# A change to a kernel

A Trainium2 kernel in raw Bass. Each change is traced through the code before it is run; then its result is given, and at the end why.

## The inputs

From the reference program:

~~~python
kernel_name = 'mk_flamingo_gated_d1_seqx_r4_21a56a'
~~~

The reference program's inputs, by name, type and shape:

~~~text
x: float32 [2, 1024, 256]
ctx_1024: float32 [2, 77, 256]
g_xattn: float32 [1]
g_ffn: float32 [1]
L0_xattn_Wq: float32 [256, 1024]
L0_xattn_Wkv: float32 [256, 2048]
L0_xattn_Wo: float32 [1024, 256]
L0_xattn_null_kv: float32 [2, 64]
L0_xattn_q_scale: float32 [64]
L0_xattn_k_scale: float32 [64]
L0_xattn_ln_in_g: float32 [256]
L0_xattn_ln_in_b: float32 [256]
L0_xattn_ln_ctx_g: float32 [256]
L0_xattn_ln_ctx_b: float32 [256]
L0_xattn_ln_out_g: float32 [256]
L0_xattn_ln_out_b: float32 [256]
L0_ffn_Wm: float32 [3072, 256]
L0_ffn_Wp: float32 [256, 3072]
L0_ffn_Wc1: float32 [64, 256]
L0_ffn_Wc2: float32 [3072, 64]
~~~

## The kernel

This version passes the check below. Parts that the changes do not touch are left out, as marked.

~~~python
from contextlib import ExitStack
import concourse.bass as bass
from concourse import mybir
F32 = mybir.dt.float32
F32R = mybir.dt.float32r
I32 = mybir.dt.int32
ALU = mybir.AluOpType
ACT = mybir.ActivationFunctionType
AX = mybir.AxisListType
P = 128
HEADS, HD = 16, 64
SCALE = 8.0
LN_EPS = 1e-5
NORM_EPS = 1e-12
R = 0.7
RSQRT_GUESS = float(0x5F3759DF)
SPREAD = 64
class Chain:
    def __init__(self, eng, sem):
        self.eng, self.sem, self.n = eng, sem, 0
    def put(self, instruction):
        self.n += 1
        instruction.then_inc(self.sem, 1)
    def do(self, instruction):
        self.put(instruction)
        self.eng.wait_ge(self.sem, self.n)
# ... lines 27 to 34 left out
def flamingo_block(nc, x, ctx_in, g_xattn, g_ffn, Wq, Wkv, Wo, null_kv, q_scale, k_scale,
                   ln_in_g, ln_in_b, ln_ctx_g, ln_ctx_b, ln_out_g, ln_out_b,
                   WmT, WpT, Wc1T, Wc2T, WqT, out):
    B, N, D = x.shape
    J = ctx_in.shape[1]
    KEYS = J + 1
    PACK = HEADS * KEYS
# ... lines 42 to 44 left out
    TILES = B * N // P
    TPB = TILES // B
    CT = 4
    CW = CT * P
    CH = TILES // CT
    CPB = CH // B
    DK = D // P
    FULL = WmT.shape[1]
    ITER = FULL // 3
    FT = ITER // P
    FTF = FULL // P
    HID = Wc1T.shape[1]
# ... lines 57 to 61 left out
    NEW_MAX = R * ITER * B
# ... lines 63 to 67 left out
    with es:
# ... lines 69 to 86 left out
        ident = place("ident", [P, P], F32)
        ones_b = place("ones_b", [P, P], F32)
        small = place("small", [P, SMALL], F32)
        part_i = place("part_i", [P, 1], I32)
        flag = place("flag", [1, 1], I32)
# ... lines 92 to 95 left out
        rT = place("rT", [HID, P], F32)
# ... lines 97 to 131 left out
        wm_raw = place("wm_raw", [P, DK, ITER], F32)
        wp_raw = place("wp_raw", [P, FT, D], F32)
# ... lines 134 to 147 left out
        Wmh = place("Wmh", [P, DK, ITER], F32R, o_a)
        Wml = place("Wml", [P, DK, ITER], F32R, o_a + DK * ITER * 4)
        assert 2 * DK * ITER * 4 <= 2 * AB
# ... lines 151 to 167 left out
        w_c2 = place("w_c2", [HID, FULL], F32, o_e)
        over = place("over", [P, FULL], F32, o_e + FULL * 4)
        assert 2 * FULL * 4 <= o_raw - o_e
        ck = place("ck", [P, FULL], F32, o_xn1)
        assert FULL * 4 <= QC * XN
        ps = es.enter_context(nc.psum_tensor("ps", [P, 8, 512], F32))
# ... lines 174 to 177 left out
        BC = (3, 4)
# ... lines 179 to 183 left out
        def cols(name, n):
            col[name] = slice(used[0], used[0] + n)
            used[0] += n
            return small[:, col[name]]
        XG = [(0, 4), (4, 8), (8, 12), (12, 16)]
        RG = [(0, 4), (4, 8), (8, 12), (12, 16)]
        gates = cols("gates", 2)
        tg = cols("tg", 2)
        par = cols("par", 14)
# ... lines 193 to 196 left out
        qk = cols("qk", 1)
        st_x = cols("st_x", 6 * (TILES - CT)).rearrange("p (k s) -> p k s", k=TILES - CT)
        mv_x = cols("mv_x", 2 * (TILES - CT)).rearrange("p (k s) -> p k s", k=TILES - CT)
        vr_x = cols("vr_x", 2 * (TILES - CT)).rearrange("p (s k) -> p s k", s=2)
        rs_all = cols("rs_all", B + TILES)
        nb_all = cols("nb_all", B + TILES)
        rs_x, nb_x = rs_all[:, B:], nb_all[:, B:]
        st_n = cols("st_n", 18).rearrange("p (n s) -> p n s", n=3)
        mv_n = cols("mv_n", 12).rearrange("p (q n s) -> p q n s", q=2, n=3)
        var_n = cols("var_n", 6).rearrange("p (q n) -> p q n", q=2)
        rs_n = cols("rs_n", 3 * (TILES + 3)).rearrange("p (t n) -> p t n", n=3)
        nb_n = cols("nb_n", 3 * (TILES + 3)).rearrange("p (t n) -> p t n", n=3)
        rt_n = cols("rt_n", 6).rearrange("p (q n) -> p q n", q=2)
        rs_f, nb_f = (a[:, 3:, 2] for a in (rs_n, nb_n))
        ss = cols("ss", TILES * HEADS)
        rq = cols("rq", TILES * HEADS)
        rqt = cols("rqt", CT * HEADS)
        den = cols("den", 2 * HEADS).rearrange("p (a h) -> p a h", a=2)
        rden = cols("rden", 2 * HEADS).rearrange("p (a h) -> p a h", a=2)
        kss = cols("kss", B * HEADS)[0:KEYS]
# ... lines 217 to 226 stand in the diff
            nbytes = 4
            for s in shape[1:]:
                nbytes *= s
            nbytes = (nbytes + 31) // 32 * 32
            g_at[0] += nbytes
            assert g_at[0] <= o_end, name
            return place(name, shape, dt, g_at[0] - nbytes)
        TOK = CH * CW
        gx = later("gx", [P, DK, TOK])
        gn = later("gn", [P, DK, TOK])
        ghm = later("ghm", [P, CH, CW])
        gwm = later("gwm", [P, DK, P])
        gwp = later("gwp", [P, D])
        grow = later("grow", [P, FULL])
        gtmp = later("gtmp", [P, FULL])
        geq = later("geq", [P, FULL])
        gidx = later("gidx", [P, FULL])
        gidx_i = later("gidx_i", [P, FULL], I32)
# ... lines 245 to 259 left out
        y_out = [sem(f"y_out{c}") for c in range(CH)]
# ... lines 261 to 263 left out
        pool_chain, dve_chain, act_chain = sem("pool_chain"), sem("dve_chain"), sem("act_chain")
# ... lines 265 to 268 left out
        pe_q, squared, ss_ready, rq_max, rq_guess, rq_ready = map(
            sem, ("pe_q", "squared", "ss_ready", "rq_max", "rq_guess", "rq_ready"))
# ... lines 271 to 277 left out
        filled, pe_par, z_first = sem("filled"), sem("pe_par"), sem("z_first")
        wm_hi, wm_lo, wp_hi, wp_lo = map(sem, ("wm_hi", "wm_lo", "wp_hi", "wp_lo"))
        zf_ready, pe_cT, xc_hi, xc_lo = map(sem, ("zf_ready", "pe_cT", "xc_hi", "xc_lo"))
        pe_h, h_hi, h_lo, pe_y, y_ready = map(sem, ("pe_h", "h_hi", "h_lo", "pe_y", "y_ready"))
# ... lines 282 to 287 left out
        search_pe, search_dve, ck_copied, flag_ready = map(
            sem, ("search_pe", "search_dve", "ck_copied", "flag_ready"))
        g_w, g_h, g_relu, g_y, g_add, g_small, g_pe, g_copy, g_iota, g_out, g_sum, g_z, g_turn = map(
            sem, ("g_w", "g_h", "g_relu", "g_y", "g_add", "g_small", "g_pe", "g_copy", "g_iota", "g_out", "g_sum",
# ... lines 292 to 295 left out
        g_out2 = [sem(f"g_out{c}") for c in range(CH)]
# ... lines 297 to 315 left out
        def kb_block(b, g, s):
            return KB[HD * s:HD * s + HD, b, 4 * g:4 * g + 4, KEYS * s:KEYS * s + KEYS]
# ... lines 318 to 320 left out
        def general_dve(dve):
# ... lines 322 to 326 left out
            dve.wait_ge(g_iota, 3)
# ... lines 328 to 334 left out
            for t in range(TILES):
                dve.tensor_scalar(z[:, 0, :], resid[:, t, :], rs_f[:, t:t + 1], nb_f[:, t:t + 1],
                                  ALU.mult, ALU.add).then_inc(g_z, 1)
# ... lines 338 to 343 left out
            dve.sem_inc(g_y, CH)
            dve.sem_inc(g_relu, CH)
            dve.sem_inc(g_add, CH)
            K = 24 + 4 * B * FTF
            with dve.Fori(0, 3) as s:
                at = [2]
                def do(ins):
                    at[0] += 1
                    ins.then_inc(g_sum, 1)
                    dve.wait_ge(g_sum, s * K + at[0])
                do(dve.memset(gn[:, :, :], 0.0))
                dve.memset(gs[:, 30:31], 0.0)
                with dve.Fori(0, FTF) as j:
                    n0 = CH * (s * FTF + j)
                    for c in range(CH):
                        dve.wait_ge(g_y, n0 + CH + c + 1)
# ... lines 360 to 362 left out
                        dve.tensor_tensor(dst, dst, src, ALU.add).then_inc(g_add, 1)
                dve.wait_ge(g_add, CH * (s * FTF + FTF) + CH)
                do(dve.tensor_reduce(gp, gn[:, :, :].rearrange("p k (b t) -> p (k b) t", b=B), AX.X, ALU.add))
                dve.tensor_scalar(gp, gp, 1.0 / N, None, ALU.mult).then_inc(g_small, 1)
# ... lines 367 to 371 left out
                for b in range(B):
# ... lines 373 to 376 left out
                    with dve.Fori(0, FTF) as j:
# ... lines 378 to 381 left out
                        link(dve.tensor_scalar(gtmp[:, :], grow[:, :], mine, None, ALU.is_gt, ALU.add,
                                               accum_out=gs[:, 16:17]), 1)
# ... lines 384 to 406 left out
            for t in range(TILES):
# ... lines 408 to 410 left out
                dve.scalar_tensor_tensor(gout[:, t // CT % 2, t % CT, :], ps[:, t % 2, 0:D], tg[:, 1:2],
                                         resid[:, t, :], ALU.mult, ALU.add).then_inc(g_out, 1)
        @block.sync
        def _(sp):
# ... lines 415 to 438 left out
            sp.dma_start(wp_raw[:, :, :], wp_v[:, 0:FT, :]).then_inc(wm_in, 16)
            sp.dma_start(wm_raw[:, :, :], wm_v[:, :, 0:ITER]).then_inc(wm_in, 16)
            sp.wait_ge(pe_vw, TILES)
            sp.dma_start(w_c2[:, :], Wc2T).then_inc(wc_in, 16)
# ... lines 443 to 454 left out
            sp.wait_ge(flag_ready, 1)
            go = sp.value_load(flag[0:1, 0:1])
            with sp.If(go > 0):
                with sp.Fori(0, 3) as s:
                    with sp.Fori(0, FTF) as j:
                        sp.wait_ge(g_y, CH * (s * FTF + j) + CH)
# ... lines 461 to 470 left out
        def _(pool):
# ... lines 472 to 475 left out
            with nc.allow_non_contiguous_dma(reason="the null key for every head"):
                for b in range(B):
                    pool.dma_start(kn[J:KEYS, b, :].rearrange("o (h d) -> o h d", h=HEADS),
                                   null_kv[0:1, :].unsqueeze(1).to_broadcast([1, HEADS, HD])).then_inc(nullk_in, 16)
# ... lines 480 to 493 left out
            def add_attention(s):
# ... lines 495 to 499 left out
                pool.tensor_tensor(resid[:, s, :], resid[:, s, :], u[:, s % 2, :],
                                   ALU.add).then_inc(x1_ready, 1)
# ... lines 502 to 510 left out
            pool.iota(part_i[:, :], pattern=[[0, 1]], base=0, channel_multiplier=1).then_inc(g_iota, 1)
# ... lines 512 to 531 left out
            for t in range(9, TILES):
                pool.wait_ge(y_scaled, t - 8)
                pool.tensor_tensor(yo[:, t // CT % 2, t % CT, :], yo[:, t // CT % 2, t % CT, :], resid[:, t, :],
                                   ALU.add).then_inc(y_added, 1)
            pool.wait_ge(flag_ready, 1)
            go = pool.value_load(flag[0:1, 0:1])
            with pool.If(go > 0):
                pool.iota(gidx_i[:, :], pattern=[[1, FULL]], base=0, channel_multiplier=0).then_inc(g_iota, 1)
                pool.iota(gfid_i[:, :], pattern=[[P, FTF]], base=0, channel_multiplier=1).then_inc(g_iota, 1)
                pool.wait_ge(g_iota, 3)
# ... lines 542 to 544 left out
        def _(act):
# ... lines 546 to 610 left out
            def squares(i):
                act.wait_ge(pe_q, i + 1)
                if i:
                    act.wait_ge(ss_ready, i)
                b0 = QP[i][0]
                act.activation(sq[:, :], ps[:, b0:b0 + 2, :].rearrange("p b n -> p (b n)"),
                               ACT.Square).then_inc(squared, 1)
# ... lines 618 to 656 left out
            def probs_high(s, g):
                if s < 0:
                    return
                k0, k1 = PG[g]
                n = len(PG) * s + g
                act.wait_ge(pe_pT, n + 1)
                act.activation(ph[:, k0:k1, :],
                               ps[:, BT[n % 2], 0:P * (k1 - k0)].rearrange("p (m t) -> p m t", t=P),
                               ACT.Copy).then_inc(p_hi, 1)
            def ffn_in(f, k0=0, k1=CT):
                act.wait_ge(rs_ready, CT * f + k1 + 1)
                if f:
                    act.wait_ge(pe_cT, DK * f)
                else:
                    act.wait_ge(pe_xT, QC)
                for k in range(k0, k1):
                    s = CT * f + k
                    act.activation(z[:, k, :], resid[:, s, :], ACT.Identity, scale=rs_f[:, s:s + 1],
                                   bias=nb_f[:, s:s + 1]).then_inc(zf_ready, 1)
            def xc_high(f):
                for h in range(DK):
                    act.wait_ge(pe_cT, DK * f + h + 1)
                    act.activation(xch[f][:, h, :], ps[:, BCF[f][h], :], ACT.Copy).then_inc(xc_hi, 1)
            def hidden_high(n):
                f, j = n // FT, n % FT
                act.wait_ge(pe_h, n + 1)
                act.activation(hh[f][:, j, :], ps[:, hidden_bank(n), :], ACT.Relu,
                               accum_out=hs[:, j, f:f + 1]).then_inc(h_hi, 1)
            def wm_high(h):
                act.wait_ge(wm_in, 32)
                act.wait_ge(pe_scores, 3 * TPB)
                act.activation(Wmh[:, h, :], wm_raw[:, h, :], ACT.Copy).then_inc(wm_hi, 1)
            def wp_high(h):
                act.wait_ge(pe_q, TILES)
                act.activation(Wph[:, 4 * h:4 * h + 4, :], wp_raw[:, 4 * h:4 * h + 4, :], ACT.Copy).then_inc(wp_hi, 1)
# ... lines 692 to 704 left out
            squares(0)
            squares(1)
            key_blocks(0)
            key_blocks(1)
            squares(2)
# ... lines 710 to 712 left out
            squares(3)
# ... lines 714 to 718 left out
            squares(4)
            for n in range(6, 12):
                a_high(n)
            squares(5)
# ... lines 723 to 725 left out
            squares(6)
# ... lines 727 to 729 left out
            squares(7)
            for t in range(1, TILES):
                n = {9: 0, 10: 4, 13: 8, 14: 12}.get(t)
                probs_high(t - 1, 0)
                probs_high(t - 1, 1)
                exps(t)
                if t in TURN:
                    xn_high(TURN[t])
                if n is not None:
                    hidden_high(n)
# ... lines 740 to 746 stand in the diff
                if t == 9:
                    wp_high(0)
                if t >= 2:
# ... lines 750 to 761 stand in the diff
                if t >= 2:
# ... lines 763 to 770 stand in the diff
                    xc_high(1)
                if t == 14:
                    ffn_in(2)
# ... lines 774 to 783 stand in the diff
            ffn_in(3, 0, 2)
            hidden_high(2 * FT)
            ffn_in(3, 2, 3)
            hidden_high(2 * FT + 1)
            row_norms(t + 2)
            hidden_high(2 * FT + 2)
            ffn_in(3, 3, 4)
            for j in range(3, 6):
                hidden_high(2 * FT + j)
            xc_high(3)
# ... lines 794 to 797 left out
            act.wait_ge(h_lo, FT * CH)
            for n, bank in enumerate((0, 5, 3)):
                act.wait_ge(search_pe, 3 + n)
                act.activation(ck[:, ITER * n:ITER * n + ITER], ps[:, bank:bank + 2, :].rearrange("p b n -> p (b n)"),
                               ACT.Copy).then_inc(ck_copied, 1)
            act.wait_ge(tanh_done, 1)
            for t in range(9, TILES):
                if t == 12:
                    act.wait_ge(y_out[1], 16)
                act.wait_ge(pe_y, t + 1)
                act.activation(yo[:, t // CT % 2, t % CT, :], ps[:, y_bank(t), 0:D], ACT.Copy,
                               scale=tg[:, 1:2]).then_inc(y_scaled, 1)
            act.wait_ge(flag_ready, 1)
            go = act.value_load(flag[0:1, 0:1])
            with act.If(go > 0):
                with act.Fori(0, 3) as s:
                    with act.Fori(0, FTF) as j:
                        for c in range(CH):
                            act.wait_ge(g_h, CH * (s * FTF + j) + c + 1)
                            act.wait_ge(g_y, CH * (s * FTF + j) + CH)
# ... lines 818 to 827 left out
        def _(dve):
            chain = Chain(dve, dve_chain)
            do, put = chain.do, chain.put
# ... lines 831 to 834 left out
            def variances_in(b0, n, ctx):
                if ctx:
                    put(dve.tensor_scalar(vr_x[0:J, 0, 0:B], mv_x[0:J, 0:B, 1], LN_EPS, None, ALU.add))
                do(dve.tensor_scalar(vr_x[:, 0, b0:b0 + n], mv_x[:, b0:b0 + n, 1], 1.0 + LN_EPS, LN_EPS * LN_EPS,
                                     ALU.mult, ALU.add))
            def first_norm():
                dve.memset(vr_x[:, :, 0:B], 1.0).then_inc(filled, 1)
                dve.memset(mv_x[:, 0:B, :], 0.0).then_inc(filled, 1)
                dve.wait_ge(filled, 2)
                dve.wait_ge(ctx_dma, 16)
                for b in range(B):
                    put(dve.bn_stats(st_x[0:J, b, :], cx[:, b, :]))
                dve.wait_ge(x_in[0], 16)
                for k in range(CT):
                    (put if k < CT - 1 else do)(dve.bn_stats(st_x[:, B + k, :], resid[:, k, :]))
                for b in range(B):
                    put(dve.bn_aggr(mv_x[0:J, b, :], st_x[0:J, b, :]))
                for k in range(CT):
                    (put if k < CT - 1 else do)(dve.bn_aggr(mv_x[:, B + k, :], st_x[:, B + k, :]))
# ... lines 854 to 858 left out
            def later_stats(g):
                t0, t1 = XG[g]
                dve.wait_ge(x_in[g], 16)
                for t in range(t0, t1):
                    put(dve.bn_stats(st_x[:, t - CT, :], resid[:, t, :]))
            def later_norm():
                n = TILES - CT
                dve.wait_ge(dve_chain, chain.n)
                for k in range(n):
                    (put if k < n - 1 else do)(dve.bn_aggr(mv_x[:, k, :], st_x[:, k, :]))
# ... lines 869 to 872 left out
            def context():
                for b in range(B):
                    dve.tensor_scalar(cz[:, b, :], cx[:, b, :], rs_all[0:J, b:b + 1], nb_all[0:J, b:b + 1],
                                      ALU.mult, ALU.add).then_inc(cz_ready, 1)
            def xn_whole(c):
# ... lines 878 to 881 left out
                for k in range(DK):
                    dve.tensor_scalar(xf[:, k, :], ps[:, XB[c], QW * k:QW * k + QW], in_gb[:, 0, k:k + 1],
                                      in_gb[:, 1, k:k + 1], ALU.mult, ALU.add).then_inc(xn_full, 1)
            def sum_squares(i):
                dve.wait_ge(squared, i + 1)
                dve.tensor_reduce(ss[:, HEADS * i:HEADS * i + HEADS], sq[:, :].rearrange("p (h d) -> p h d", d=HD),
                                  AX.X, ALU.add).then_inc(ss_ready, 1)
            def sums_max(r):
                t0, t1 = RG[r]
                dve.wait_ge(ss_ready, t1)
                v = ss[:, HEADS * t0:HEADS * t1]
                dve.tensor_scalar(v, v, NORM_EPS * NORM_EPS, None, ALU.max).then_inc(rq_max, 1)
            def query_norms(r):
# ... lines 895 to 899 left out
                dve.scalar_tensor_tensor(y, tt, 1.5, y, ALU.add, ALU.mult).then_inc(rq_ready, 1)
            def scale_scores(t, g):
                h0, n = SG[g]
                if g == 0:
                    dve.wait_ge(rq_ready, [i for i, (a, b) in enumerate(RG) if a <= t < b][0] + 1)
# ... lines 905 to 928 left out
            def variances(t):
                n0, n1 = norms(t)
                par = t % 2
                dve.tensor_scalar(var_n[:, par, n0:n1], mv_n[:, par, n0:n1, 1], LN_EPS, None,
                                  ALU.add).then_inc(var_ready, 1)
            def inverse_roots(t):
# ... lines 935 to 940 left out
                do(dve.scalar_tensor_tensor(y, tt, 1.5, y, ALU.add, ALU.mult))
                dve.scalar_tensor_tensor(nb_n[:, t, n0:n1], mv_n[:, par, n0:n1, 0], -1.0, y,
                                         ALU.mult, ALU.mult).then_inc(rs_ready, 1)
            def probs_low(s, g):
                if s < 0:
                    return
                k0, k1 = PG[g]
                n = len(PG) * s + g
                dve.wait_ge(p_hi, n + 1)
                dve.tensor_tensor(pl[:, k0:k1, :],
                                  ps[:, BT[n % 2], 0:P * (k1 - k0)].rearrange("p (m t) -> p m t", t=P),
                                  ph[:, k0:k1, :].bitcast(F32), ALU.subtract).then_inc(p_lo, 1)
            def xc_low(f):
                for h in range(DK):
                    dve.wait_ge(xc_hi, DK * f + h + 1)
                    dve.tensor_tensor(xcl[f][:, h, :], ps[:, BCF[f][h], :],
                                      xch[f][:, h, :].bitcast(F32), ALU.subtract).then_inc(xc_lo, 1)
            def context_turned():
                dve.wait_ge(pe_czT, 1)
                for k in range(DK):
                    dve.tensor_scalar(cT[:, k, :], ps[:, 5, B * J * k:B * J * k + B * J],
                                      cx_gb[:, 0, k:k + 1], cx_gb[:, 1, k:k + 1],
                                      ALU.mult, ALU.add).then_inc(cT_ready, 1)
            def null_values():
                dve.wait_ge(zeroed, 2)
                for s in range(2):
                    half = slice(HD * s, HD * s + HD)
                    at = P + KEYS * s + J
                    dve.tensor_copy(VB[half, :, :, at:at + 1].rearrange("p i b o -> p (i b) o"),
                                    nv[half, :].unsqueeze(1).to_broadcast([HD, PAIRS * B, 1])).then_inc(nullv_put, 1)
            def key_sums(b):
                dve.wait_ge(k_squared, b + 1)
                do(dve.tensor_reduce(
                    krt[:, HEADS * b:HEADS * b + HEADS], ksq[:, b, :].rearrange("p (h d) -> p h d", d=HD),
                    AX.X, ALU.add))
                if b == B - 1:
                    dve.tensor_scalar(kss, krt, NORM_EPS * NORM_EPS, None, ALU.max).then_inc(kss_ready, 1)
            def scale_keys():
# ... lines 979 to 981 left out
                do(dve.scalar_tensor_tensor(krk, krt, 1.5, krk, ALU.add, ALU.mult))
                for b in range(B):
                    kv = kn[:, b, :].rearrange("p (h d) -> p h d", d=HD)
                    dve.tensor_tensor(kv, kv, krk[:, HEADS * b:HEADS * b + HEADS].unsqueeze(2).to_broadcast(
                        [KEYS, HEADS, HD]), ALU.mult).then_inc(khat_ready, 1)
# ... lines 987 to 997 left out
            def hidden_low(n):
                f, j = n // FT, n % FT
                dve.wait_ge(h_hi, n + 1)
# ... lines 1001 to 1004 left out
                dve.tensor_tensor(Wml[:, h, :], wm_raw[:, h, :], Wmh[:, h, :].bitcast(F32),
                                  ALU.subtract).then_inc(wm_lo, 1)
            def add_ffn(t):
                f, k = t // CT, t % CT
                if f >= 2 and k == 0:
                    dve.wait_ge(y_out[f - 2], 16)
# ... lines 1011 to 1016 stand in the diff
            context_turned()
            xn_whole(0)
            for h in range(DK):
                dve.wait_ge(wq_hi, h + 1)
                dve.tensor_tensor(Wql[:, h, :], wq_raw[:, h, :], Wqh[:, h, :].bitcast(F32),
                                  ALU.subtract).then_inc(wq_lo, 1)
# ... lines 1023 to 1027 left out
            sum_squares(0)
            later_stats(1)
            later_stats(2)
            sum_squares(1)
            later_stats(3)
            later_norm()
            sum_squares(2)
            for n in range(3):
                a_low(n)
            sum_squares(3)
# ... lines 1038 to 1043 left out
            sum_squares(4)
            for n in range(6, 12):
                a_low(n)
            sum_squares(5)
            for n in range(len(VWJ)):
                values_low(n)
            sum_squares(6)
# ... lines 1051 to 1055 left out
            sum_squares(7)
            for t in range(1, TILES):
# ... lines 1058 to 1062 left out
                probs_low(t - 1, 0)
                probs_low(t - 1, 1)
# ... lines 1065 to 1069 left out
                probs_low(t - 1, 2)
                if y is not None:
                    add_ffn(y)
                if n is not None:
                    hidden_low(n + 1)
                if t in (7, 8):
                    wm_low(t - 7)
                if t >= 2:
# ... lines 1078 to 1110 stand in the diff
            stats(t, 2)
            variances(t)
            inverse_roots(t)
            add_ffn(7)
            for j in range(2):
                hidden_low(2 * FT + j)
            t += 1
            stats(t, 2)
            variances(t)
            hidden_low(2 * FT + 2)
            inverse_roots(t)
            for j in range(3, 6):
                hidden_low(2 * FT + j)
            xc_low(3)
            for j in range(6, FT):
# ... lines 1126 to 1169 stand in the diff
                general_dve(dve)
            with dve.Else():
                dve.nop()
        @block.tensor
        def _(pe):
            def three(dst, lh, ll, rh, rl, first, last):
                pe.matmul(dst, lh, rh, start=first, stop=False)
                pe.matmul(dst, lh, rl, start=False, stop=False)
                return pe.matmul(dst, ll, rh, start=False, stop=last)
            def turn_x(c):
# ... lines 1180 to 1185 left out
                elif c == 2:
                    pe.wait_ge(squared, 3)
                elif c == 4:
                    pe.wait_ge(a_lo, 11)
                elif c >= 5:
                    pe.wait_ge(squared, TPB + 2 * (c - 5))
                for h in range(DK):
                    for k in range(QT):
                        at = QW * h + P * k
                        mm = pe.transpose(ps[:, XB[c], at:at + P], z[:, (QT * c + k) % CT, P * h:P * h + P], ident[:, :])
                mm.then_inc(pe_xT, 1)
            def queries(i, halves=(0, 1)):
                c, k0 = i // QT, P * (i % QT)
                if 0 in halves:
# ... lines 1200 to 1204 left out
                    elif i == 1:
                        pe.wait_ge(k_copied, 4)
                    elif i == 2:
                        pe.wait_ge(squared, 2)
                    elif i == 3:
                        pe.wait_ge(kb_put, 4 * B)
                    elif i == 4:
                        pe.wait_ge(xn_full, DK * 4)
                    elif i == 5:
# ... lines 1214 to 1216 left out
                if 1 in halves and i in (8, 10, 12):
                    pe.wait_ge(xn_full, DK * (6 + (i - 8) // 2))
                for n in halves:
# ... lines 1220 to 1223 left out
                if 1 in halves:
                    mm.then_inc(pe_q, 1)
            def turn_parameters():
                pe.wait_ge(gb_in, 16 * 4)
                pe.wait_ge(par_in, 16 * 6)
                pe.transpose(ps[:, 7, 0:7], rows[0:7, 0:P], ident[0:7, 0:7])
                pe.transpose(ps[:, 7, 7:11], rows[0:4, P:2 * P], ident[0:4, 0:4]).then_inc(pe_par, 1)
            def context_turn():
                pe.wait_ge(cz_ready, B)
                for k in range(DK):
                    for b in range(B):
                        mm = pe.transpose(ps[:, 5, J * (B * k + b):J * (B * k + b) + J],
                                          cz[:, b, P * k:P * k + P], ident[0:J, 0:J])
# ... lines 1237 to 1245 left out
            def values():
                pe.wait_ge(wv_in, 16)
                for g, (i0, n) in enumerate(VG):
# ... lines 1249 to 1258 left out
            def key_turns(b):
                pe.wait_ge(khat_ready, b + 1)
                for i in range(PAIRS):
# ... lines 1262 to 1268 left out
                    pe.transpose(ps[:, KTB[b][i // 4], KEYS * (i % 4):KEYS * (i % 4) + KEYS],
                                 kn[:, b, P * i:P * i + P], ident[0:KEYS, 0:KEYS]).then_inc(pe_kT, 1)
# ... lines 1271 to 1286 left out
            def values_times_wo(n):
# ... lines 1288 to 1293 left out
                elif n == 2:
                    pe.wait_ge(a_lo, 9)
                elif n == 3:
                    pe.wait_ge(a_lo, 10)
                elif n >= 4:
                    pe.wait_ge(vw_lo, n - 3)
                for r in range(2):
                    lo, hi = P * (m + r), min(P * (m + r) + P, PACK)
                    pairs = [i for i in range(PAIRS) if PAIRW * i < hi and PAIRW * (i + 1) > lo]
                    for i in pairs:
                        at = P + lo - PAIRW * i
# ... lines 1305 to 1307 left out
            def scores(t, g):
                c, k0, b = t // QT, P * (t % QT), t // TPB
# ... lines 1310 to 1320 left out
            def attend(s, g):
                if s < 0:
                    return
                b = s // TPB
# ... lines 1325 to 1333 left out
            def turn_probs(s, g):
# ... lines 1335 to 1337 left out
                if g == 0:
# ... lines 1339 to 1342 left out
                    for f, after in enumerate((8, 12)):
# ... lines 1344 to 1348 left out
                for m in range(k0, k1):
                    mm = pe.transpose(ps[:, BT[n % 2], P * (m - k0):P * (m - k0) + P],
                                      E[:, s % 2, P * m:P * m + P], ident[:, :])
                mm.then_inc(pe_pT, 1)
            def turn_ffn_in(f, after):
# ... lines 1354 to 1356 left out
                elif f == 2:
# ... lines 1358 to 1360 left out
                for h in range(DK):
                    for k in range(CT):
                        mm = pe.transpose(ps[:, BCF[f][h], P * k:P * k + P], z[:, k, P * h:P * h + P], ident[:, :])
                    mm.then_inc(pe_cT, 1)
            def hidden_tile(n):
# ... lines 1366 to 1373 left out
                elif n in (8, 9, 16, 17):
                    pe.wait_ge(y_ready, {8: 3, 9: 4, 16: 5, 17: 6}[n])
                elif n in (18, 19):
                    pe.wait_ge(p_lo, 3 * TILES)
                else:
                    pe.wait_ge(h_lo, n - 1 if n < 16 else n - 3)
                for k in range(DK):
                    w = slice(P * j, P * j + P)
# ... lines 1382 to 1394 stand in the diff
                elif t == 7:
                    pe.wait_ge(xc_lo, DK * 3)
                elif t == 8:
# ... lines 1398 to 1410 stand in the diff
            turn_x(0)
            keys(0)
            turn_x(1)
            keys(1)
            values()
            queries(0)
# ... lines 1417 to 1438 left out
            for t in range(1, TILES):
# ... lines 1440 to 1447 left out
                if t <= TPB:
                    queries(TPB - 1 + t, (0,))
                elif n is not None:
                    hidden_tile(n)
                elif y is not None:
                    project(y)
# ... lines 1454 to 1459 left out
                if t <= TPB:
                    queries(TPB - 1 + t, (1,))
                elif n is not None:
                    hidden_tile(n + 2)
                    hidden_tile(n + 3)
                elif y is not None:
                    project(y + 1)
# ... lines 1467 to 1471 left out
            project(6)
            attend(t - 1, 0)
            turn_probs(t - 1, 2)
            attend(t - 1, 1)
            attend(t - 1, 2)
            project(7)
            for j in range(6):
                hidden_tile(2 * FT + j)
# ... lines 1480 to 1523 stand in the diff
                for t in range(TILES):
                    pe.wait_ge(g_z, 2 * t + 1)
                    for k in range(DK):
                        mm = pe.transpose(ps[:, t % 2, P * k:P * k + P], z[:, 0, P * k:P * k + P], ident[:, :])
                    mm.then_inc(g_turn, 1)
                with pe.Fori(0, 3) as s:
                    pe.wait_ge(g_small, s * G_SMALL + 1)
                    pe.sem_inc(held, 1)
                    with pe.Fori(0, FTF) as j:
                        n0 = CH * (s * FTF + j)
                        pe.wait_ge(g_w, (s * FTF + j) * 32 + 32)
                        pe.wait_ge(g_relu, n0 + CH)
                        for c in range(CH):
# ... lines 1537 to 1540 left out
                        for c in range(CH):
                            pe.wait_ge(g_relu, n0 + CH + c + 1)
                            pe.wait_ge(g_add, n0 + CH + c - 1)
# ... lines 1544 to 1553 left out
                    for b in range(B):
                        if b:
                            pe.wait_ge(g_small, s * G_SMALL + 3 + b)
                        for j in range(6):
                            mm = pe.matmul(ps[:, j, :], gr[:, b, :], w_c2[:, 512 * j:512 * j + 512],
# ... lines 1559 to 1562 left out
                        for j in range(FTF):
                            mm = pe.transpose(ps[:, 6, j:j + 1], grow[0:1, P * j:P * j + P], ident[0:1, 0:1])
# ... lines 1565 to 1568 left out
                for t in range(TILES):
                    if t >= 2:
                        pe.wait_ge(g_out, t - 1)
                    for k in range(DK):
                        mm = pe.transpose(ps[:, t % 2, P * k:P * k + P], gx[:, k, P * t:P * t + P], ident[:, :])
# ... lines 1574 to 1602 left out
~~~

## The check

Each version is built for the chip and then run in the instruction-level simulator with its race detector on. The run must end, and the outputs must be finite and agree with the reference within bounds. A version can fail by a data race, a semaphore race, a deadlock, NaN or inf, wrong values, a read of memory that it has not written, or a refusal by the build. The simulator fills memory that was never written with NaN and refuses most reads of bytes that still belong to an earlier tile.

## Change 1, to the kernel above

~~~diff
--- before.py
+++ after.py
@@ -217,10 +217,10 @@
         krk = cols("krk", B * HEADS)[0:KEYS]
         krt = cols("krt", B * HEADS)[0:KEYS]
         hs = cols("hs", FT * CH).rearrange("p (j c) -> p j c", j=FT)
-        hb = cols("hb", FT * B).rearrange("p (j b) -> p j b", j=FT)
         plT = cols("plT", DK * B).rearrange("p (k b) -> p k b", k=DK)
         srch = cols("srch", 16)
         cmax = cols("cmax", 3)
+        onec = cols("onec", 1)
         assert used[0] <= SMALL, used[0]
         g_at = [o_xn]
         def later(name, shape, dt=F32):
@@ -740,7 +740,12 @@
                 probs_high(t - 1, 2)
                 if n is not None:
                     hidden_high(n + 1)
+                if t == 8:
+                    ffn_in(0)
                 attention_out(t - 1)
+                if t == 8:
+                    squares(TPB - 1 + t)
+                    xc_high(0)
                 if t == 7:
                     wm_high(0)
                     wm_high(1)
@@ -750,12 +755,10 @@
                     row_norms(t)
                 if t in NORMS:
                     query_norms(NORMS[t])
-                if t <= TPB:
+                if t < TPB:
                     if t + 1 in TURN:
                         norm_x(TURN[t + 1])
                     squares(TPB - 1 + t)
-                if t == 8:
-                    xc_high(0)
                 if n is not None:
                     hidden_high(n + 2)
                     hidden_high(n + 3)
@@ -763,8 +766,6 @@
                     norm_out(t - 2)
                 if t == 9:
                     wp_high(1)
-                if t == 7:
-                    ffn_in(0)
                 if t == 11:
                     ffn_in(1)
                 if t == 12:
@@ -774,10 +775,11 @@
                 if t == 15:
                     xc_high(2)
             t = TILES
+            for g in range(2):
+                probs_high(t - 1, g)
             row_norms(t)
+            probs_high(t - 1, 2)
             norm_out(t - 2)
-            for g in range(3):
-                probs_high(t - 1, g)
             attention_out(t - 1)
             row_norms(t + 1)
             norm_out(t - 1)
@@ -1011,6 +1013,14 @@
                 dve.wait_ge(pe_y, t + 1)
                 dve.scalar_tensor_tensor(yo[:, f % 2, k, :], ps[:, y_bank(t), 0:D], tg[:, 1:2],
                                          resid[:, t, :], ALU.mult, ALU.add).then_inc(y_ready, 1)
+            def partition_ids():
+                pid, thr = srch[:, 3:4], srch[:, 4:5]
+                dve.memset(onec, 1.0).then_inc(filled, 1)
+                dve.wait_ge(g_iota, 1)
+                do(dve.tensor_copy(pid, part_i[:, :]))
+                do(dve.tensor_scalar(thr, pid, SPREAD - 0.5, -float(SPREAD), ALU.is_gt, ALU.mult))
+                do(dve.tensor_tensor(srch[:, 10:11], pid, thr, ALU.add))
+                do(dve.tensor_scalar(pid, srch[:, 10:11], 1.0, None, ALU.add))
             first_norm()
             context()
             parameters()
@@ -1078,33 +1088,36 @@
                     stats(t, 1)
                     stats(t, 2)
                     variances(t)
+                if t == TPB:
+                    sum_squares(TPB - 1 + t)
+                    dve.wait_ge(ss_ready, TILES)
+                    xc_low(0)
                 if t in NORMS:
                     sums_max(NORMS[t])
                 if t >= 2:
                     inverse_roots(t)
                 if t in NORMS:
                     query_norms(NORMS[t])
-                if t <= TPB:
+                if t < TPB:
                     sum_squares(TPB - 1 + t)
                 if n is not None:
                     hidden_low(n + 2)
                     hidden_low(n + 3)
                 if y is not None:
                     add_ffn(y + 1)
-                if t == 8:
-                    dve.wait_ge(ss_ready, TILES)
-                    xc_low(0)
                 if t == 12:
                     xc_low(1)
                 if t == 15:
                     xc_low(2)
+            partition_ids()
             t = TILES
+            for g in range(2):
+                probs_low(t - 1, g)
             stats(t, 1)
             stats(t, 2)
             variances(t)
             inverse_roots(t)
-            for g in range(3):
-                probs_low(t - 1, g)
+            probs_low(t - 1, 2)
             add_ffn(6)
             t += 1
             stats(t, 1)
@@ -1126,44 +1139,41 @@
                 hidden_low(2 * FT + j)
             for j in range(FT):
                 hidden_low(3 * FT + j)
-            dve.tensor_reduce(hb[:, :, :], hs[:, :, :].rearrange("p j (b c) -> p j b c", b=B), AX.X,
+            bm, lo, w, pid, thr, cnt, ind, c_old, c_new, met = (srch[:, n:n + 1] for n in range(10))
+            pid_0, need = srch[:, 10:11], srch[:, 11:12]
+            add_ffn(8)
+            dve.wait_ge(search_pe, 1)
+            dve.tensor_reduce(plT[:, :, :], ps[:, BC[0]:BC[0] + DK, 0:CH].rearrange("p k (b c) -> p k b c", b=B), AX.X,
                               ALU.add).then_inc(search_dve, 1)
-            add_ffn(8)
-            bm, lo, w, pid, thr, cnt, ind, c_old, c_new, short = (srch[:, n:n + 1] for n in range(10))
-            dve.wait_ge(search_pe, 1)
-            dve.tensor_scalar(plT[:, :, :].rearrange("p k b -> p (k b)"), ps[:, BC[0], 0:DK * B], 1.0 / N, None,
-                              ALU.mult).then_inc(search_dve, 1)
             dve.wait_ge(search_pe, 2)
             for b in range(B):
                 dve.tensor_scalar(rT[:, HD * b:HD * b + HD], ps[0:HID, BC[1], b:b + 1].to_broadcast([HID, HD]),
-                                  0.0, None, ALU.max).then_inc(search_dve, 1)
-            dve.wait_ge(g_iota, 1)
-            do(dve.tensor_copy(pid, part_i[:, :]))
-            do(dve.tensor_scalar(thr, pid, SPREAD - 0.5, -float(SPREAD), ALU.is_gt, ALU.mult))
-            do(dve.scalar_tensor_tensor(pid, pid, 1.0, thr, ALU.add, ALU.add))
-            for n in range(3):
-                dve.wait_ge(ck_copied, n + 1)
-                (put if n < 2 else do)(dve.tensor_reduce(cmax[:, n:n + 1], ck[:, ITER * n:ITER * n + ITER], AX.X, ALU.max,
-                                      apply_absolute_value=True))
+                                  1.0 / N, 0.0, ALU.mult, ALU.max).then_inc(search_dve, 1)
+            for n, bank in enumerate((0, 5, 3)):
+                dve.wait_ge(search_pe, 3 + n)
+                (put if n < 2 else do)(dve.tensor_reduce(cmax[:, n:n + 1], ps[:, bank:bank + 2, :].rearrange(
+                    "p b n -> p (b n)"), AX.X, ALU.max, apply_absolute_value=True))
             do(dve.tensor_reduce(bm, cmax, AX.X, ALU.max))
             put(dve.tensor_scalar(lo, bm, -1.01, -1e-30, ALU.mult, ALU.add))
             do(dve.tensor_scalar(w, bm, 2.02 / SPREAD, 2e-30 / SPREAD, ALU.mult, ALU.add))
-            for n in range(2):
-                do(dve.tensor_scalar(thr, pid, w, lo, ALU.mult, ALU.add))
-                do(dve.tensor_scalar(over[:, :], ck[:, :], thr, None, ALU.is_gt, ALU.add, accum_out=cnt))
-                dve.tensor_scalar(ind, cnt, ITER - 0.5, None, ALU.is_gt).then_inc(search_dve, 1)
-                dve.wait_ge(search_pe, 6 + n)
-                do(dve.tensor_scalar(lo, ps[:, BC[0], 0:1], w, lo, ALU.mult, ALU.add))
-                do(dve.tensor_scalar(w, w, 1.0 / SPREAD, None, ALU.mult))
-            put(dve.tensor_scalar(over[:, 0:ITER], ck[:, 0:ITER], lo, None, ALU.is_gt, ALU.add, accum_out=c_old))
-            do(dve.tensor_scalar(over[:, ITER:FULL], ck[:, ITER:FULL], lo, None, ALU.is_gt, ALU.add, accum_out=c_new))
+            do(dve.tensor_scalar(thr, pid, w, lo, ALU.mult, ALU.add))
+            dve.wait_ge(ck_copied, 3)
+            do(dve.tensor_scalar(over[:, :], ck[:, :], thr, None, ALU.is_gt, ALU.add, accum_out=cnt))
+            dve.tensor_scalar(ind, cnt, ITER - 0.5, None, ALU.is_gt).then_inc(search_dve, 1)
+            do(dve.tensor_scalar(bm, w, 1.0 / SPREAD, None, ALU.mult))
+            dve.wait_ge(search_pe, 6)
+            do(dve.tensor_scalar(lo, ps[:, BC[0], 0:1], w, lo, ALU.mult, ALU.add))
+            do(dve.tensor_scalar(thr, pid_0, bm, lo, ALU.mult, ALU.add))
+            put(dve.tensor_scalar(over[:, 0:ITER], ck[:, 0:ITER], thr, None, ALU.is_gt, ALU.add, accum_out=c_old))
+            do(dve.tensor_scalar(over[:, ITER:FULL], ck[:, ITER:FULL], thr, None, ALU.is_gt, ALU.add, accum_out=c_new))
             do(dve.tensor_tensor(cnt, c_old, c_new, ALU.add))
-            dve.tensor_scalar(short, cnt, ITER - 0.5, None, ALU.is_lt).then_inc(search_dve, 1)
+            dve.tensor_scalar(ind, cnt, ITER - 0.5, None, ALU.is_gt).then_inc(search_dve, 1)
+            dve.wait_ge(search_pe, 7)
+            do(dve.tensor_scalar(met, ps[:, BC[0], 0:1], pid, None, ALU.is_equal))
+            dve.tensor_tensor(c_new, c_new, met, ALU.mult).then_inc(search_dve, 1)
             dve.wait_ge(search_pe, 8)
-            do(dve.tensor_copy(srch[0:1, 10:12], ps[0:1, BC[1], 0:2]))
-            do(dve.tensor_scalar(srch[0:1, 12:13], srch[0:1, 11:12], float(FULL), srch[0:1, 10:11],
-                                 ALU.mult, ALU.add))
-            dve.tensor_scalar(flag[:, :], srch[0:1, 12:13], NEW_MAX, None, ALU.is_gt).then_inc(flag_ready, 1)
+            do(dve.tensor_scalar(need[0:1], ps[0:1, BC[1], 1:2], -float(FULL), float(FULL * B), ALU.mult, ALU.add))
+            dve.tensor_scalar(flag[:, :], ps[0:1, BC[1], 0:1], need[0:1], NEW_MAX, ALU.add, ALU.is_gt).then_inc(flag_ready, 1)
             dve.wait_ge(flag_ready, 1)
             go = dve.value_load(flag[0:1, 0:1])
             with dve.If(go > 0):
@@ -1382,13 +1392,17 @@
                     mm = three(ps[:, hidden_bank(n), :], Wmh[:, k, w], Wml[:, k, w],
                                xch[f][:, k, :], xcl[f][:, k, :], k == 0, k == DK - 1)
                 mm.then_inc(pe_h, 1)
-            def project(t):
+            def project(t, halves=(0, 1)):
                 f, k = t // CT, t % CT
-                if t == 0:
+                if 0 not in halves:
+                    pass
+                elif t == 0:
                     pe.wait_ge(wp_lo, 2)
                 if t < 6:
                     pe.wait_ge(h_lo, FT * f + FT)
-                if t in (2, 3, 5, 10):
+                if 0 not in halves:
+                    pass
+                elif t in (2, 3, 5, 10):
                     pe.wait_ge(y_ready, t - 1)
                 elif t > 10:
                     pe.wait_ge(y_scaled, t - 10)
@@ -1398,13 +1412,14 @@
                     pe.wait_ge(y_ready, 7)
                 elif t == 9:
                     pe.wait_ge(o_copied, TILES)
-                for j in range(FT):
+                for j in range(FT // 2 * halves[0], FT // 2 * (halves[-1] + 1)):
                     if t >= 8:
                         pe.wait_ge(h_lo, FT * f + j + 1)
                     w = slice(P * k, P * k + P)
                     mm = three(ps[:, y_bank(t), 0:D], hh[f][:, j, w], hl[f][:, j, w],
                                Wph[:, j, :], Wpl[:, j, :], j == 0, j == FT - 1)
-                mm.then_inc(pe_y, 1)
+                if 1 in halves:
+                    mm.then_inc(pe_y, 1)
             pe.wait_ge(consts, 1)
             turn_parameters()
             context_turn()
@@ -1480,44 +1495,49 @@
             turn_ffn_in(3, t)
             for j in range(6, FT):
                 hidden_tile(2 * FT + j)
+            def pooled_sums(j):
+                pe.wait_ge(h_hi, 3 * FT + j + 1)
+                for k in range(DK):
+                    mm = pe.matmul(ps[:, BC[k], 0:CH], wp_raw[:, j, P * k:P * k + P], hs[:, j, :],
+                                   start=j == 0, stop=j == FT - 1)
+                if j == FT - 1:
+                    mm.then_inc(search_pe, 1)
+            def candidates():
+                pe.wait_ge(search_dve, 1 + B)
+                for j, bank in enumerate((0, 1, 5, 6, 3, 4)):
+                    mm = pe.matmul(ps[:, bank, :], rT[:, :], w_c2[:, 512 * j:512 * j + 512], start=True, stop=True)
+                    if j % 2:
+                        mm.then_inc(search_pe, 1)
+            def count(n):
+                pe.wait_ge(search_dve, 2 + B + n)
+                pe.wait_ge(ck_copied, 3)
+                pe.matmul(ps[:, BC[0], 0:1], ones_b[:, :], srch[:, 6:7], start=True, stop=True).then_inc(search_pe, 1)
             for j in range(FT):
                 hidden_tile(3 * FT + j)
-            project(8)
+                if j >= 2:
+                    pooled_sums(j - 2)
+            project(8, (0,))
+            pooled_sums(FT - 2)
+            pooled_sums(FT - 1)
+            project(8, (1,))
             pe.wait_ge(search_dve, 1)
-            for k in range(DK):
-                for j in range(FT):
-                    mm = pe.matmul(ps[:, BC[0], B * k:B * k + B], wp_raw[:, j, P * k:P * k + P], hb[:, j, :],
-                                   start=j == 0, stop=j == FT - 1)
-            mm.then_inc(search_pe, 1)
-            pe.wait_ge(search_dve, 2)
             pe.wait_ge(wc_in, 32)
             for k in range(DK):
                 mm = pe.matmul(ps[0:HID, BC[1], 0:B], w_c1[:, k, :], plT[:, k, :], start=k == 0, stop=k == DK - 1)
             mm.then_inc(search_pe, 1)
-            pe.wait_ge(search_dve, 2 + B)
-            for j, bank in enumerate((0, 1, 5, 6, 3, 4)):
-                mm = pe.matmul(ps[:, bank, :], rT[:, :], w_c2[:, 512 * j:512 * j + 512], start=True, stop=True)
-                if j % 2:
-                    mm.then_inc(search_pe, 1)
-            project(9)
+            project(9, (0,))
+            candidates()
+            project(9, (1,))
             project(10)
             project(11)
-            for n in range(2):
-                if n == 0:
-                    project(12)
-                else:
-                    project(13)
-                    project(14)
-                pe.wait_ge(search_dve, 3 + B + n)
-                pe.wait_ge(ck_copied, 3)
-                pe.matmul(ps[:, BC[0], 0:1], ones_b[:, :], srch[:, 6:7], start=True, stop=True).then_inc(search_pe, 1)
+            count(0)
+            project(12)
+            project(13)
+            count(1)
+            project(14)
+            pe.wait_ge(search_dve, 4 + B)
+            pe.matmul(ps[0:1, BC[1], 0:2], onec[:, :], srch[:, 8:10], start=True, stop=True).then_inc(search_pe, 1)
             project(15)
-            pe.wait_ge(search_dve, 5 + B)
-            for n in range(2):
-                for h in range(B):
-                    mm = pe.matmul(ps[0:1, BC[1], n:n + 1], ident[:, HD * h:HD * h + 1], srch[:, 8 + n:9 + n],
-                                   start=h == 0, stop=h == B - 1)
-            mm.then_inc(search_pe, 1)
             pe.wait_ge(flag_ready, 1)
             go = pe.value_load(flag[0:1, 0:1])
             with pe.If(go > 0):
~~~

### Trace

1. Hunks in order.
 - Columns: `hb` (FT*B) goes, `onec` (1) comes.
 - ACT t == 8: `ffn_in(0)` moves from the end of t == 7 to before `attention_out(7)`; `squares(15)` and `xc_high(0)` follow it.
 - ACT tail: `probs_high(15, 0)` and `(15, 1)` go before `row_norms(16)`, group 2 after it.
 - DVE: new `partition_ids()` (srch columns 3, 4, 10, `onec`, `filled`, `g_iota`); at t == TPB `sum_squares(15)` and `xc_low(0)` move up; the tail mirrors ACT.
 - DVE search: PSUM sums go to `plT`, `cmax` reads PSUM, the second round is reworked, `met` and `need` are new.
 - PE: `project` takes halves; `pooled_sums`, `candidates` and `count` are added; banks BC = 3, 4 and 0, 1, 5, 6; `search_pe`, `search_dve`.

2. Sizes. Six matmuls of 512 columns give FULL = 3072, so ITER = 1024 and FT = 8. TILES = 16, TPB = 8, B = 2, CH = 4. Rows split at P and 2P give D = 256, DK = 2. The columns shrink by 15, so `assert used[0] <= SMALL` cannot newly fail.

3. Do the search counters still match? DVE increments `search_dve` at: the plT reduce (1), two rT writes (2, 3), first `ind` (4), second `ind` (5), `c_new` times `met` (6). PE waits: 1 before w_c1, `1 + B` = 3 in `candidates`, `2 + B + n` = 4 and 5 in `count`, `4 + B` = 6 at the end. `search_pe`: pooled 1, w_c1 2, candidates 3, 4, 5, counts 6 and 7, final 8. DVE waits 1, 2, 3 to 5, 6, 7, 8. Each threshold is reached by its intended producer.

4. `pooled_sums(j)` waits `h_hi >= 3 * FT + j + 1`: j = 0 gives 25, j = 7 gives 32. `hidden_high` writes `hs[:, j, f]` with `accum_out` and increments `h_hi`; the count also covers f = 0 to 2 of the same j. The removed `search_dve` wait only protected `hb`, which is gone. Two accumulation groups are open at once, k = 0 in bank 3 and k = 1 in bank 4. The Trainium skill's PSUM page confines a `first_mm` clear to one bank, so neither clears the other.

5. Could hidden tiles or project(8) use banks 3 and 4 during the pooled groups? `hidden_bank` and `y_bank` are left out. Project(10) waits `y_ready` 9, which is tile 8, fitting a shared bank, and runs after `candidates` while its six banks may still be unread; that points to y banks outside {0, 1, 5, 6, 3, 4}. Hidden tiles wait `h_lo` n - 3, so they rotate over four banks, and two remain for the turned FFN input; its `xc_low(3)` read precedes tile 24's operands. Nothing printed shows an overlap.

6. `project(t, (0,))` runs j = 0..3, `(1,)` runs 4..7; start is at j = 0, stop at j = 7, and `pe_y` rises only in the second half. The guards with `0 not in halves` skip bank waits already taken in the first half. Between halves, candidates write other banks.

7. Bank reuse: w_c1 writes bank 4 after `search_dve` 1, when the reduce over `BC[0]:BC[0] + DK` has read it. Candidates start after 3, so rT has read bank 4 and, DVE being FIFO, all hidden_low reads are done. `count(0)` overwrites bank 3 after `ck_copied` 3 and after `ind`, which follows the waited `cmax` reduces. The final matmul into bank 4 is later still.

8. ACT copies `ps[:, bank:bank + 2, :]` after `search_pe` 3 + n, while DVE reduces the same banks on the same threshold. Nothing orders these two reads. The PSUM page says two engines reading one bank and quadrant at once collide on the chip. Both accesses only read, neither can change what the other sees in the memory model, and writes are fenced by step 7. Whether the detector counts read against read is not shown; this is the main risk.

9. Search arithmetic. `plT` is unscaled; 1/N is applied before max with 0, equal by linearity. Round one sets `lo` as before. Round two uses thresholds `pid_0 * bm + lo`, pid_0 = 0..63; the one at 0 is exactly `lo`, already known to have at least ITER above. With K satisfied, `met` picks pid = K, so pid_0 = K - 1: the same threshold as the earlier `lo` after round two. `c_new` is column 8, `met` column 9, matching `srch[:, 8:10]`. The flag is sum + FULL*B - FULL*met count, against NEW_MAX: with two matches the correction is 0.

10. New operands: `onec` is written by `memset` well before; the later waited DVE steps and `search_dve` 6 follow it in a FIFO queue. `pid_0` and `pid` are written by `do` steps before use. `need[0:1]` is a waited [1,1] scalar. Every DVE instruction has one PSUM tensor input at most. `filled` rises to 3 only after the wait for 2.

11. Does the t == 8 move deadlock? `ffn_in(0)` needs `rs_ready` 5 and `pe_xT`, both early. `squares(15)` needs `pe_q` 16 and `ss_ready` 15; DVE reaches sum_squares(15) without needing later ACT work except what precedes it. `xc_high(0)` waits `pe_cT` from `turn_ffn_in(0, 8)`, whose calling condition is left out. If it stood before turn_probs(7, 0)'s transposes, ACT would block in probs_high(7, 0); the printed hidden_tile(0) at t = 9 allows a later place. No printed line forms the cycle. `t < TPB` drops only the `squares(15)` that moves up, and queries end at t = 8.

12. Tail: ACT does probs 0, 1, then row_norms(16); DVE does probs_low 0, 1, then variances(16), inverse_roots(16), probs_low 2. Producers stay in matching order, and turn_probs(15, 2) can run once groups 0 and 1 are drained.

13. Search tail: add_ffn(8) needs `pe_y` 9, which PE gives before waiting `search_dve` 1; project(10) then needs `y_ready` 9, and project(11) a `y_scaled` that ACT gives after its ck copies, whose candidates are already issued. No cycle.

14. Weighing: counters, banks and values close. The riskiest new access is the DVE `cmax` read beside ACT's copy, both reads, with the next write fenced by `pe.wait_ge(ck_copied, 3)` and `search_dve`. The second risk is the unseen place of turn_ffn_in(0). A pass is the more likely outcome.

Verdict before the run: it passes the check (chance of passing: 64 in 100).

### Result

The version failed with a data race.

~~~text
PsumBankConflict: PSUM bank conflict (core 0): Activation READ(ps) and the earlier DVE READ(ps) both use PSUM bank 0, partitions 0-31, and nothing orders them: the earlier instruction is DVE instruction #490 and engine Activation is only synchronized with DVE instructions through #489.
Prior Instruction I-2130 : DVE TensorReduce wait:S[search_pe]>=3 out=[dt.float32@small_51_set+1119:[[1176, 128], [1, 1]]] in=[dt.float32@ps_set:[[4096, 128], [1, 1024]]] op=AluOpType.max axis=AxisListType.X apply_absolute_value=True  update:S[dve_chain]++1
Current Instruction I-1051 : ACT Activation wait:S[search_pe]>=3 out=[dt.float32@ck_123_set:[[3072, 128], [1, 1024]]] in=[dt.float32@ps_set:[[4096, 128], [1, 1024]], 0, 1, 0] func=ActivationFunctionType.Copy  update:S[ck_copied]++1
Prior Instruction Traceback:
  File 
~~~

## Trying a fix

Step 8 found it: DVE's `cmax` reduce (#490) and ACT's `ck` copy both read bank 0 after `search_pe` 3; ACT is synchronized with DVE only through #489. The pairs at 5 and 3 repeat it. Making each reduce wait for its own copy orders all three.

~~~diff
--- before.py
+++ after.py
@@ -1152,4 +1152,5 @@
             for n, bank in enumerate((0, 5, 3)):
                 dve.wait_ge(search_pe, 3 + n)
+                dve.wait_ge(ck_copied, n + 1)
                 (put if n < 2 else do)(dve.tensor_reduce(cmax[:, n:n + 1], ps[:, bank:bank + 2, :].rearrange(
                     "p b n -> p (b n)"), AX.X, ALU.max, apply_absolute_value=True))
~~~

`ck_copied` reaches n + 1 only when copy n has finished, so each reduce follows the copy of its own two banks, while later copies read other banks. ACT's copies need no later DVE step, so no cycle arises. `count(0)` still waits for `ind`, which follows the reduces. The remaining risk is a second fault in the reworked search or in a left-out bank choice, neither of which the printed lines show. Chance of passing: 86 in 100.

The patched version passed the check.

The run confirms the order of copy before reduce on all three bank pairs; the patched version was not run on a chip. The patch cures the fault and keeps the PSUM source of `cmax`. It gives up the overlap of each reduce with its own copy, though a reduce may still overlap a later pair's copy. `dve.wait_ge(ck_copied, 3)` is now redundant. The forecast's "no cycle" rested partly on ACT lines left out before the copies; the pass bears it out.

## Why change 1 failed

The Trainium skill's PSUM page decides the case: two engines on one bank and 32-partition quadrant at once collide, reads against reads included. Before the change, `dve.wait_ge(ck_copied, n + 1)` stood before each reduce, and the source was `ck` in SBUF.

A chip would be harmed too when the reads overlap: that page reports ScalarE-read with VectorE-read raising `PSUM_COLLISION` on 20 of 20 executes, mostly with wrong data.

The trace in hindsight. Step 8 found the exact pair and then let it go: "Both accesses only read, neither can change what the other sees in the memory model". It had just said that the PSUM page calls this a collision, which was the ground for expecting a failure; the result shows that the race detector reports such a PSUM bank conflict. Equal thresholds on both engines, and the removed `ck_copied` wait in the diff, showed it before the run. Step 14 repeated the error by counting a fence on the next write as protection for two concurrent reads.

Step 7's claim that `count(0)` is safely ordered concerns later accesses and does not bear on this pair. The second worry, the place of `turn_ffn_in(0, 8)` in step 11, did not materialise: the patched version leaves that move alone and passes. The recounted semaphore totals in step 3 (`search_dve` to 6, `search_pe` to 8) hold.

To carry over. When a change moves a read from an SBUF copy back to its PSUM source, check that a wait still orders it against the copying engine's read, since two waits on the producer alone do not; two engines reading one PSUM bank and quadrant need an order between them just as a read and a write do.
